# Routed experts: gate/up weights streamed per slot tile through a four-deep ring, and the hidden activation produced already transposed

A Trainium2 kernel in raw Bass, reviewed for correctness before it was run.

## The reference

~~~python
import numpy as np
import jax
import jax.numpy as jnp
def _softmax(x, axis=-1):
    return jax.nn.softmax(x, axis=axis)
def _gelu(x):
    return jax.nn.gelu(x, approximate=True)
def _silu(x):
    return jax.nn.silu(x)
def _sigmoid(x):
    return jax.nn.sigmoid(x)
def _layernorm(x, axis=-1, eps=1e-05):
    m = jnp.mean(x, axis=axis, keepdims=True)
    v = jnp.var(x, axis=axis, keepdims=True)
    return (x - m) / jnp.sqrt(v + eps)
def _scatter_add(tgt, idx, src, axis=0):
    return tgt.at[idx].add(src)
def _segment_sum(src, seg, n):
    return jax.ops.segment_sum(src, seg, n)
kernel_name = 'mk_macaron_d1_jaxref_r8_b718cc'
def setup_inputs(seed: int=0):
    np.random.seed(seed)
    _w = jnp.asarray
    def _L0_attn_setup():
        import jax, jax.numpy as jnp
        import numpy as np
        import math
        D_MODEL = 128
        N_HEADS = 16
        D_HEAD = D_MODEL // N_HEADS
        MAX_SEQ_LEN = 256
        BASE = 10000.0
        def _rope_tables(L):
            pos = jnp.arange(L, dtype=jnp.float32)[:, None]
            freqs = jnp.exp(-math.log(BASE) * jnp.arange(0, D_HEAD, 2, dtype=jnp.float32) / D_HEAD)
            angles = pos * freqs
            return (jnp.sin(angles), jnp.cos(angles))
        def _apply_rope(x, sin, cos):
            s = sin[None, :, None, :]
            c = cos[None, :, None, :]
            x_even, x_odd = (x[..., ::2], x[..., 1::2])
            rot_even = x_even * c - x_odd * s
            rot_odd = x_even * s + x_odd * c
            return jnp.stack([rot_even, rot_odd], axis=-1).reshape(x.shape)
        key = jax.random.key(seed)
        k0, k1, k2, k3, k4 = jax.random.split(key, 5)
        B, L = (2, 256)
        scale = 1.0 / math.sqrt(D_MODEL)
        return {'x': jax.random.normal(k0, (B, L, D_MODEL), dtype=jnp.float32), 'W_q': jax.random.normal(k1, (D_MODEL, D_MODEL), dtype=jnp.float32) * scale, 'W_k': jax.random.normal(k2, (D_MODEL, D_MODEL), dtype=jnp.float32) * scale, 'W_v': jax.random.normal(k3, (D_MODEL, D_MODEL), dtype=jnp.float32) * scale, 'W_o': jax.random.normal(k4, (D_MODEL, D_MODEL), dtype=jnp.float32) * scale}
    _L0_attn_in = _L0_attn_setup()
    def _L0_ffn_setup():
        import jax, jax.numpy as jnp
        import numpy as np
        B, S, H, F, E = (1, 256, 128, 256, 8)
        def _swiglu(x, wg, wu, wd):
            return jax.nn.silu(x @ wg.T) * (x @ wu.T) @ wd.T
        key = jax.random.key(seed)
        ks = jax.random.split(key, 8)
        sc = 1.0 / np.sqrt(H)
        scf = 1.0 / np.sqrt(F)
        return {'hidden_states': jax.random.normal(ks[0], (B, S, H), jnp.float32), 'gate_w': jax.random.normal(ks[1], (E, H), jnp.float32) * sc, 'shared_gate': jax.random.normal(ks[2], (F, H), jnp.float32) * sc, 'shared_up': jax.random.normal(ks[3], (F, H), jnp.float32) * sc, 'shared_down': jax.random.normal(ks[4], (H, F), jnp.float32) * scf, 'r_gate': jax.random.normal(ks[5], (E, F, H), jnp.float32) * sc, 'r_up': jax.random.normal(ks[6], (E, F, H), jnp.float32) * sc, 'r_down': jax.random.normal(ks[7], (E, H, F), jnp.float32) * scf}
    _L0_ffn_in = _L0_ffn_setup()
    _d = {'L0_attn_x': _L0_attn_in['x'], 'L0_attn_W_q': _L0_attn_in['W_q'], 'L0_attn_W_k': _L0_attn_in['W_k'], 'L0_attn_W_v': _L0_attn_in['W_v'], 'L0_attn_W_o': _L0_attn_in['W_o'], 'L0_ffn_gate_w': _L0_ffn_in['gate_w'], 'L0_ffn_shared_gate': _L0_ffn_in['shared_gate'], 'L0_ffn_shared_up': _L0_ffn_in['shared_up'], 'L0_ffn_shared_down': _L0_ffn_in['shared_down'], 'L0_ffn_r_gate': _L0_ffn_in['r_gate'], 'L0_ffn_r_up': _L0_ffn_in['r_up'], 'L0_ffn_r_down': _L0_ffn_in['r_down']}
    _x0 = _d['L0_attn_x']
    _d['L0_attn_x'] = jax.random.normal(jax.random.fold_in(jax.random.key(seed), 1), (8, 256, 128), dtype=_x0.dtype)
    del _x0
    return _d
def reference(L0_attn_x, L0_attn_W_q, L0_attn_W_k, L0_attn_W_v, L0_attn_W_o, L0_ffn_gate_w, L0_ffn_shared_gate, L0_ffn_shared_up, L0_ffn_shared_down, L0_ffn_r_gate, L0_ffn_r_up, L0_ffn_r_down):
    def _L0_attn_ref(x, W_q, W_k, W_v, W_o):
        import jax, jax.numpy as jnp
        import numpy as np
        import math
        D_MODEL = 128
        N_HEADS = 16
        D_HEAD = D_MODEL // N_HEADS
        MAX_SEQ_LEN = 256
        BASE = 10000.0
        def _rope_tables(L):
            pos = jnp.arange(L, dtype=jnp.float32)[:, None]
            freqs = jnp.exp(-math.log(BASE) * jnp.arange(0, D_HEAD, 2, dtype=jnp.float32) / D_HEAD)
            angles = pos * freqs
            return (jnp.sin(angles), jnp.cos(angles))
        def _apply_rope(x, sin, cos):
            s = sin[None, :, None, :]
            c = cos[None, :, None, :]
            x_even, x_odd = (x[..., ::2], x[..., 1::2])
            rot_even = x_even * c - x_odd * s
            rot_odd = x_even * s + x_odd * c
            return jnp.stack([rot_even, rot_odd], axis=-1).reshape(x.shape)
        B, L, _ = x.shape
        sin, cos = _rope_tables(L)
        q = (x @ W_q.T).reshape(B, L, N_HEADS, D_HEAD)
        k = (x @ W_k.T).reshape(B, L, N_HEADS, D_HEAD)
        v = (x @ W_v.T).reshape(B, L, N_HEADS, D_HEAD)
        q = _apply_rope(q, sin, cos)
        k = _apply_rope(k, sin, cos)
        scores = jnp.einsum('blhd,bshd->bhls', q, k) / math.sqrt(D_HEAD)
        weights = jax.nn.softmax(scores, axis=-1)
        out = jnp.einsum('bhls,bshd->blhd', weights, v).reshape(B, L, D_MODEL)
        return out @ W_o.T
    def _L0_ffn_ref(hidden_states, gate_w, shared_gate, shared_up, shared_down, r_gate, r_up, r_down):
        import jax, jax.numpy as jnp
        import numpy as np
        B, S, H, F, E = (1, 256, 128, 256, 8)
        def _swiglu(x, wg, wu, wd):
            return jax.nn.silu(x @ wg.T) * (x @ wu.T) @ wd.T
        b, s, h = hidden_states.shape
        x = hidden_states.reshape(-1, h)
        shared_out = _swiglu(x, shared_gate, shared_up, shared_down)
        logits = x @ gate_w.T
        top_id = jnp.argmax(logits, axis=-1)
        score = jax.nn.sigmoid(jnp.max(logits, axis=-1))
        xs = x * score[:, None]
        def body(acc, ws):
            wg, wu, wd, e = ws
            xe = jnp.where((top_id == e)[:, None], xs, 0.0)
            return (acc + _swiglu(xe, wg, wu, wd), None)
        acc0 = jnp.zeros_like(x)
        routed_out, _ = jax.lax.scan(body, acc0, (r_gate, r_up, r_down, jnp.arange(E)))
        return (shared_out + routed_out).reshape(b, s, h)
    x = L0_attn_x
    x = x + 0.5 * _L0_ffn_ref(_layernorm(x, axis=-1), L0_ffn_gate_w, L0_ffn_shared_gate, L0_ffn_shared_up, L0_ffn_shared_down, L0_ffn_r_gate, L0_ffn_r_up, L0_ffn_r_down)
    x = x + _L0_attn_ref(_layernorm(x, axis=-1), L0_attn_W_q, L0_attn_W_k, L0_attn_W_v, L0_attn_W_o)
    x = x + 0.5 * _L0_ffn_ref(_layernorm(x, axis=-1), L0_ffn_gate_w, L0_ffn_shared_gate, L0_ffn_shared_up, L0_ffn_shared_down, L0_ffn_r_gate, L0_ffn_r_up, L0_ffn_r_down)
    return x
_drawn_inputs = setup_inputs
def setup_inputs(seed=0):
    import zlib
    import numpy as np
    out = dict(_drawn_inputs(seed))
    spreads = {}
    factors = {}
    for name, (base, spread) in spreads.items():
        noise = np.random.default_rng([zlib.crc32(name.encode()), seed]).standard_normal(out[name].shape)
        drawn = base * np.exp(spread * noise) if base else spread * noise
        out[name] = jnp.asarray(drawn.astype(out[name].dtype))
    for name, factor in factors.items():
        out[name] = (out[name] * factor).astype(out[name].dtype)
    return out
~~~

## The kernel before

This version passed the check below.

Parts that the change does not touch are left out, as marked.

~~~python
from contextlib import ExitStack
import concourse.bass as bass
from concourse import mybir
from concourse.alu_op_type import AluOpType as ALU
import numpy as np
ACT = mybir.ActivationFunctionType
AX = mybir.AxisListType
F32 = mybir.dt.float32
BF16 = mybir.dt.bfloat16
I32 = mybir.dt.int32
U32 = mybir.dt.uint32
P = 128
D = 128
B, L = 8, 256
H, DH = 16, 8
F = 256
E = 8
N = B * L
TILES = N // P
CHUNK = 4
CHUNKS = TILES // CHUNK
SLOT_TILES = TILES + E - 1
LOAD = 4
LOADS = -(-SLOT_TILES // LOAD)
ROW = D + 1
EPS = 1e-5
KROWS = 64
MCOL = 6 * DH
QUADS = H // 4
def build(nc, x_in, wqkv_in, wo_in, wgate_in, shgu_in, shdn_in, rgu_in, rdn_in, tab_in, tabb_in, out):
    ctx = ExitStack()
    with ctx:
        def sb(name, shape, dt):
            return ctx.enter_context(nc.sbuf_tensor(name, shape, dt))
        def sem(name):
            return ctx.enter_context(nc.semaphore(name))
        def sems(name, n):
            return [sem(f"{name}{i}") for i in range(n)]
        x = sb("x", [P, TILES, D], F32)
        wqkv = sb("wqkv", [D, 3 * D], F32)
        wo = sb("wo", [D, D], F32)
        wgate = sb("wgate", [D, 32], F32)
        shgu = sb("shgu", [D, 2 * F], F32)
        shdn = sb("shdn", [P, 2, D], F32)
        rgu = sb("rgu", [D, E * 2 * F], F32)
        rdn = sb("rdn", [P, E * 2 * D], F32)
        tab = sb("tab", [P, TAB_COLS], F32)
        tabb = sb("tabb", [P, TABB_COLS], BF16)
        ident = tab[:, 0:P]
        cos = tab[:, P:P + 2 * DH].rearrange("p (t n) -> p t n", t=2)
        sin = tab[:, P + 2 * DH:P + 4 * DH].rearrange("p (t n) -> p t n", t=2)
        o = P + 4 * DH
        steps128 = tab[:, o:o + 16]
        before = tab[:, o + 16:o + 80].rearrange("p (e f) -> p e f", e=E)
        eminus8 = tab[:, o + 80:o + 88]
        tile_no = tab[:, o + 88:o + 88 + SLOT_TILES]
        token_no = tab[:, o + 88 + SLOT_TILES:o + 88 + SLOT_TILES + TILES]
        spare_no = tab[:, o + 88 + SLOT_TILES + TILES:TAB_COLS]
        identb = tabb[:, 0:P]
        upper = tabb[:, P:2 * P]
# ... lines 61 to 80 left out
        estart128 = sb("estart128", [P, E], F32)
        eend = sb("eend", [P, E], F32)
        slot8 = sb("slot8", [P, TILES, E], F32)
        slotf = sb("slotf", [P, TILES], F32)
        slot = sb("slot", [P, TILES], U32)
        ended = sb("ended", [1, SLOT_TILES, E], F32)
        expertf = sb("expertf", [1, SLOT_TILES], F32)
        expert = sb("expert", [1, SLOT_TILES], I32)
        xs = sb("xs", [P, TILES, ROW], F32)
        sgate = sb("sgate", [P, 2, 512], F32)
        sh = sb("sh", [P, 2, 2, 512], F32)
        xg = sb("xg", [P, SLOT_TILES, ROW], F32)
        spare = sb("spare", [P, SLOT_TILES], I32)
        xgT = sb("xgT", [P, 2, P], F32)
        rsg = sb("rsg", [P, 2, F], F32)
        rh = sb("rh", [P, 2, F], F32)
        rhT = sb("rhT", [P, 2, 2, P], F32)
        ys = sb("ys", [P, SLOT_TILES, D], F32)
        yg = xs[:, :, 0:D]
        xs_dram = nc.dram_tensor("xs_sorted", (SLOT_TILES * P, ROW), F32, kind="Internal").ap()
        xs_slots = xs_dram.rearrange("(j p) d -> p j d", p=P)
        y_dram = nc.dram_tensor("y_by_token", (N + SLOT_TILES * P, D), F32, kind="Internal").ap()
        stats2 = sb("stats2", [P, 2, 6], F32)
        meanvar2 = sb("meanvar2", [P, 2, 2, 2], F32)
        rstd2 = sb("rstd2", [P, 2, 2], F32)
        xn2 = sb("xn2", [P, 2, 2, D], F32)
        xnT2 = sb("xnT2", [D, 2, L], F32)
        rc = sb("rc", [P, 2, 2 * D], F32)
        rs = sb("rs", [P, 2, 2 * D], F32)
        rot = sb("rot", [P, 2, 2 * D], F32)
        rem = sb("rem", [P, 2, 2 * D], F32)
        parts = [sb(f"parts{u}", [P, 2, 2, H, KROWS], BF16) for u in range(2)]
# ... lines 113 to 122 left out
        oT = sb("oT", [D, L], F32)
        bank = [ctx.enter_context(nc.psum_tensor(f"bank{i}", [P, 512], F32)) for i in range(8)]
        work, sbank, stbank, pvbank = bank[0:2], bank[2:4], bank[4:7], bank[7]
        x_loaded = sems("x_loaded", CHUNKS)
        gate_loaded = sem("gate_loaded")
        tab_loaded, shw_loaded, rw_loaded, aw_loaded = (sem(n) for n in ("tab_loaded", "shw_loaded", "rw_loaded", "aw_loaded"))
        consts_set, slots_set, slots_cleared = sem("consts_set"), sem("slots_set"), sem("slots_cleared")
        ln_stats, ln_rstd, xn_ready = sem("ln_stats"), sem("ln_rstd"), sem("xn_ready")
        xT_filled, xT_copied = sem("xT_filled"), sem("xT_copied")
        lgT_filled, lgT_copied, lg_filled, lg_copied = (sem(n) for n in ("lgT_filled", "lgT_copied", "lg_filled", "lg_copied"))
        top_ready, tanh_ready, score_ready, onehot_ready = (sem(n) for n in ("top_ready", "tanh_ready", "score_ready", "onehot_ready"))
        rank_filled, slot_ready, xs_ready, scattered = (sem(n) for n in ("rank_filled", "slot_ready", "xs_ready", "scattered"))
        expert_ready = sem("expert_ready")
        sg_filled, su_filled, ssilu, sh_ready, sy_filled, sy_added = (sem(n) for n in ("sg_filled", "su_filled", "ssilu", "sh_ready", "sy_filled", "sy_added"))
        xg_loaded = sems("xg_loaded", LOADS)
        gT_filled, gT_copied, gu_filled, rsilu, rh_ready = (sem(n) for n in ("gT_filled", "gT_copied", "gu_filled", "rsilu", "rh_ready"))
        hT_filled, hT_copied, ry_filled, ys_ready = (sem(n) for n in ("hT_filled", "hT_copied", "ry_filled", "ys_ready"))
        y_scattered, y_loaded = sem("y_scattered"), sems("y_loaded", CHUNKS)
        ffn_added, out_stored = sem("ffn_added"), sem("out_stored")
        waited = sem("waited")
        dve_step, pool_step = sem("dve_step"), sem("pool_step")
        uses = ["back", "qa", "ka", "mb", "oT", "wo", "xT", "qb", "kb", "ma"]
        lag = dict(back=-1, qa=1, ka=1, mb=0, oT=-1, wo=-1, xT=3, qb=1, kb=1, ma=1)
        filled = {n: sem("filled_" + n) for n in uses + ["qkv0", "qkv1"]}
        emptied = {n: sem("emptied_" + n) for n in uses + ["qkv0", "qkv1"]}
        a_stats, a_rstd, a_xn = sem("a_stats"), sem("a_rstd"), sem("a_xn")
        roped, rotated, part1, rem_ready, part2, part3, vx_ready = (sem(n) for n in ("roped", "rotated", "part1", "rem_ready", "part2", "part3", "vx_ready"))
        s_filled, s_reduced, m_split = sem("s_filled"), sem("s_reduced"), sem("m_split")
        st_filled, exp_done, pv_done, pv_copied = sem("st_filled"), sem("exp_done"), sem("pv_done"), sem("pv_copied")
        o_ready = sem("o_ready")
        def wait_apart(eng, s, value):
            eng.wait_ge(s, value)
# ... lines 155 to 169 left out
        PAR = 2
        FIRST_LOOPED, END_LOOPED = 2, B - 3 - (B - 3 - 2) % PAR
# ... lines 172 to 181 left out
        HH = H // 2
        EARLY_TURNED = ((0, 2), (0, 4), (1, 2))
# ... lines 184 to 203 left out
                turn(j, j % 2, lambda d, j=j: 0 <= j + d < SLOT_TILES)
        block = ctx.enter_context(nc.Block())
        @block.sync
        def _(sp):
            xv = x_in.rearrange("(c i p) d -> c p i d", p=P, i=CHUNK)
            sp.dma_start(x[:, 0:CHUNK, :], xv[0]).then_inc(x_loaded[0], 16)
            sp.dma_start(tab[:], tab_in).then_inc(tab_loaded, 16)
            sp.dma_start(tabb[:], tabb_in).then_inc(tab_loaded, 16)
            sp.dma_start(wgate[:], wgate_in).then_inc(gate_loaded, 16)
            for c in range(1, CHUNKS):
                sp.dma_start(x[:, c * CHUNK:(c + 1) * CHUNK, :], xv[c]).then_inc(x_loaded[c], 16)
            sp.dma_start(shgu[:], shgu_in).then_inc(shw_loaded, 16)
            sp.dma_start(shdn[:], shdn_in).then_inc(shw_loaded, 16)
            sp.wait_ge(slots_set, 1)
            sp.dma_start(xs_slots, xg[:]).then_inc(slots_cleared, 16)
            sp.dma_start(rgu[:], rgu_in).then_inc(rw_loaded, 16)
            sp.dma_start(rdn[:], rdn_in).then_inc(rw_loaded, 16)
            sp.dma_start(wqkv[:], wqkv_in).then_inc(aw_loaded, 16)
            sp.dma_start(wo[:], wo_in).then_inc(aw_loaded, 16)
            for n in range(2):
                sp.wait_ge(scattered, 16 * TILES * (n + 1))
                for k in range(LOADS):
                    j0, j1 = k * LOAD, min((k + 1) * LOAD, SLOT_TILES)
                    sp.dma_start(xg[:, j0:j1, :], xs_slots[:, j0:j1, :]).then_inc(xg_loaded[k], 16)
                if n == 0:
                    for k in range(LOADS):
                        sp.wait_ge(xg_loaded[k], 16)
                    sp.dma_start(xs_slots[:, :, D:ROW].bitcast(I32), spare[:].unsqueeze(2), allow_slow_non_contiguous=True).then_inc(slots_cleared, 16)
                sp.wait_ge(y_scattered, 16 * SLOT_TILES * (n + 1))
                yv = y_dram[0:N, :].rearrange("(c i p) d -> c p i d", p=P, i=CHUNK)
                for c in range(CHUNKS):
                    sp.dma_start(yg[:, c * CHUNK:(c + 1) * CHUNK, :], yv[c]).then_inc(y_loaded[c], 16)
            ov = out.rearrange("(c i p) d -> c p i d", p=P, i=CHUNK)
            for c in range(CHUNKS):
                sp.wait_ge(ffn_added, TILES + (c + 1) * CHUNK)
                sp.dma_start(ov[c], x[:, c * CHUNK:(c + 1) * CHUNK, :]).then_inc(out_stored, 16)
            sp.wait_ge(out_stored, 16 * CHUNKS)
        @block.gpsimd
        def _(pool):
            g = nc.gpsimd
            st = Steps(pool, pool_step)
            g.memset(neghalf[:], -0.5).then_inc(consts_set, 1)
            pool.wait_ge(consts_set, 1)
            def ffn_rstd(n, c):
# ... lines 248 to 259 left out
            def scatter_results(n):
                for j in range(SLOT_TILES):
                    pool.wait_ge(xg_loaded[j // LOAD], 16 * (n + 1))
                    pool.wait_ge(ys_ready, n * SLOT_TILES + j + 1)
                    g.indirect_dma_start(
                        y_dram, bass.IndirectOffsetOnAxis(ap=xg[:, j, D:ROW].bitcast(U32), axis=0), ys[:, j, :], None,
# ... lines 266 to 347 left out
        def _(act):
            a = nc.scalar
            def copy_chunk(n, c):
                act.wait_ge(xT_filled, n * CHUNKS + c + 1)
                a.copy(xnT[:, c * 512:(c + 1) * 512], bank[2 + c % 2][:]).then_inc(xT_copied, 1)
            def ffn(n):
                for c in range(CHUNKS - 1 if n else 0, CHUNKS):
                    copy_chunk(n, c)
                def silu(c):
                    act.wait_ge(sg_filled, n * CHUNKS + c + 1)
                    if n * CHUNKS + c:
                        act.wait_ge(sh_ready, n * CHUNKS + c)
                    for k in range(2):
                        ins = a.activation(sgate[:, k, :], bank[2 + k][:], ACT.Silu)
                        ins.then_inc(ssilu, 1)
                act.wait_ge(top_ready, n + 1)
                a.activation(tanh_half[:], top[:], ACT.Tanh, scale=0.5).then_inc(tanh_ready, 1)
                act.wait_ge(score_ready, n + 1)
                for i in range(TILES):
                    a.activation(xs[:, i, 0:D], xn[:, i, :], ACT.Copy, scale=score[:, i:i + 1]).then_inc(xs_ready, 1)
                    if i == 3:
                        silu(0)
                for c in range(1, CHUNKS):
                    silu(c)
                r = n * SLOT_TILES
                def copy_gT(j):
                    act.wait_ge(gT_filled, r + j + 1)
                    a.copy(xgT[:, j % 2, :], bank[j % 2][:, 0:P]).then_inc(gT_copied, 1)
                def turn(j, u, has):
                    if has(1):
                        act.wait_ge(gu_filled, r + j + 2)
                        if r + j + 1 >= 2:
                            act.wait_ge(rh_ready, r + j)
                        a.activation(rsg[:, 1 - u, :], bank[3 - u][:, 0:F], ACT.Silu).then_inc(rsilu, 1)
                    if has(3):
                        copy_gT(j + 3)
                    if has(0):
                        act.wait_ge(hT_filled, r + j + 1)
                        if r + j >= 2:
                            act.wait_ge(ry_filled, r + j - 1)
                        a.copy(rhT[:, u, :, :].rearrange("p k s -> p (k s)"), bank[4 + u][:, 0:2 * P]).then_inc(hT_copied, 1)
                copy_gT(0)
                copy_gT(1)
                routed(turn)
            def turn(T):
                i, u, v = T.i, T.u, T.v
                def exponentials(h):
                    act.wait_ge(st_filled, 16 * i + h + 1)
                    if T.from_(1) or h >= 8:
                        act.wait_ge(pv_done, 4 * i + (h // 4 - 1))
                    a.activation(probs[:, h % 8, :], stbank[st_bank(u, h)][:], ACT.Exp, scale=float(DH) ** -0.5).then_inc(exp_done, 1)
                def copy_keys(half):
                    name = ("ka", "kb")[half]
                    act.wait_ge(filled[name], i + 2)
                    src = work[uses.index(name) % 2][:].bitcast(BF16).rearrange("p (r s) -> p r s", r=4)
                    for k in range(2):
                        ins = a.copy(kT[v][64 * k:64 * k + 64, 4 * half:4 * half + 4, k, :], src[64 * k:64 * k + 64])
                    ins.then_inc(emptied[name], 1)
                def part(t, rows, src, into, ready, done):
                    act.wait_ge(ready, 2 * (i + 2) + t + 1)
                    if ready is rotated and T.from_(0):
                        act.wait_ge(filled["mb"], i + 1)
                    for q in range(2):
                        part_of = src[:, t, q * D:(q + 1) * D].rearrange("p (h d) -> p h d", h=H)
                        dst = parts[u][:, t, q, :, 0:MCOL].rearrange("p h (s d) -> p h s d", s=6)[:, :, into[q], :]
                        ins = a.copy(dst, part_of.unsqueeze(2).to_broadcast([P, H, rows, DH]))
                    ins.then_inc(done, 1)
                first = lambda t: part(t, 3, rot, (slice(0, 6, 2), slice(1, 4)), rotated, part1)
                second = lambda t: part(t, 2, rem, (slice(1, 6, 4), slice(4, 6)), rem_ready, part2)
                for half in range(2):
                    for s_ in range(HH):
                        if T.e:
                            exponentials(HH * half + s_)
                        if (half, s_) == (0, 1) and T.f:
                            act.wait_ge(pv_done, 4 * i)
                            a.copy(pvs[:].rearrange("p f s -> p (f s)"), pvbank[:]).then_inc(pv_copied, 1)
                        if (half, s_) == (1, 2) and T.f:
                            act.wait_ge(filled["oT"], i)
                            a.copy(oT[:], work[0][:, 0:L]).then_inc(emptied["oT"], 1)
                        if (half, s_) == (1, 7) and T.nx:
                            act.wait_ge(filled["xT"], i + 4)
                            a.copy(xnT2[:, v, :], work[0][:, 0:L]).then_inc(emptied["xT"], 1)
                        if not T.looped and i == B and (half, s_) in EARLY_TURNED:
                            copy_chunk(1, EARLY_TURNED.index((half, s_)))
# ... lines 432 to 438 left out
                    if T.m:
                        copy_keys(half)
            act.wait_ge(consts_set, 1)
            a.activation(table_use[:, 0:1], neghalf[:, 0:1], ACT.Tanh)
            ffn(0)
# ... lines 444 to 447 left out
        def _(dve):
            v_ = nc.vector
            st = Steps(dve, dve_step)
            def normalise(o_, x_, mv, r_):
                return v_.tensor_scalar(o_, x_, mv, r_, ALU.subtract, ALU.mult)
            def moments(n, c):
                if n == 0:
                    dve.wait_ge(x_loaded[c], 16)
                else:
                    dve.wait_ge(emptied["wo"], 2 * c + 2)
                for i in range(c * CHUNK, (c + 1) * CHUNK):
                    ins = v_.bn_stats(stats[:, i, :], x[:, i, :])
# ... lines 460 to 463 left out
            def normalise_chunk(n, c):
                dve.wait_ge(ln_rstd, n * CHUNKS + c + 1)
                for i in range(c * CHUNK, (c + 1) * CHUNK):
                    ins = normalise(xn[:, i, :], x[:, i, :], meanvar[:, i, 0:1], rstd[:, i:i + 1])
                    ins.then_inc(xn_ready, 1)
            def ffn(n):
# ... lines 470 to 474 left out
                normalise_chunk(n, CHUNKS - 1)
                dve.wait_ge(lgT_filled, n + 1)
                v_.tensor_copy(lgT[:], bank[7][:]).then_inc(lgT_copied, 1)
                dve.wait_ge(lg_filled, n + 1)
                src = bank[0][:].rearrange("p (c g k) -> p g c k", c=4, g=4)[:, :, :, 0:E]
                st.link(v_.tensor_copy(lg[:].rearrange("p (g c) e -> p g c e", g=4), src))
                lg_all = lambda a_: a_[:].unsqueeze(2).to_broadcast([P, TILES, E])
                v_.tensor_reduce(top[:], lg[:], AX.X, ALU.max).then_inc(top_ready, 1)
                dve.wait_ge(top_ready, n + 1)
                st.link(v_.tensor_tensor(is_top[:], lg[:], lg_all(top), ALU.is_equal))
                em8 = eminus8.unsqueeze(1).to_broadcast([P, TILES, E])
# ... lines 486 to 488 left out
                v_.tensor_copy(onehotb[:], onehot[:]).then_inc(onehot_ready, 1)
                dve.wait_ge(tanh_ready, n + 1)
                v_.tensor_scalar(score[:], tanh_half[:], 0.5, 0.5, ALU.mult, ALU.add).then_inc(score_ready, 1)
                def shared_hidden(c):
                    k0 = n * CHUNKS + c
                    dve.wait_ge(ssilu, 2 * k0 + 2)
                    if k0 >= 2:
                        dve.wait_ge(sy_filled, k0 - 1)
                    for k in range(2):
                        dve.wait_ge(su_filled, 2 * k0 + k + 1)
                        ins = v_.tensor_tensor(sh[:, c % 2, k, :], sgate[:, k, :], bank[4 + k][:], ALU.mult)
                    ins.then_inc(sh_ready, 1)
                def shared_add(c):
                    dve.wait_ge(sy_filled, n * CHUNKS + c + 1)
                    s = slice(c * CHUNK, (c + 1) * CHUNK)
                    xc = x[:, s, :].rearrange("p i d -> p (i d)")
                    v_.scalar_tensor_tensor(out=xc, in0=bank[6][:], scalar=0.5, in1=xc, op0=ALU.mult, op1=ALU.add).then_inc(sy_added, 1)
                dve.wait_ge(rank_filled, n + 1)
                rank = bank[7][:, 0:(TILES + 1) * E].rearrange("p (i e) -> p i e", e=E)
                st.link(v_.tensor_tensor(over[:], rank[:, TILES, :].unsqueeze(2).to_broadcast([P, E, 16]),
                                         steps128.unsqueeze(1).to_broadcast([P, E, 16]), ALU.is_gt))
                st.link(v_.tensor_reduce(etiles[:], over[:], AX.X, ALU.add))
                st.link(v_.tensor_tensor(etb[:], before, etiles[:].unsqueeze(1).to_broadcast([P, E, E]), ALU.mult))
                st.link(v_.tensor_reduce(estart128[:], etb[:], AX.X, ALU.add))
                st.link(v_.tensor_tensor(slot8[:], rank[:, 0:TILES, :], estart128[:].unsqueeze(1).to_broadcast([P, TILES, E]), ALU.add))
                st.link(v_.tensor_tensor(slot8[:], slot8[:], onehot[:], ALU.mult))
                st.link(v_.tensor_reduce(slotf[:], slot8[:], AX.X, ALU.add))
                v_.tensor_copy(slot[:], slotf[:]).then_inc(slot_ready, 1)
                st.link(v_.scalar_tensor_tensor(out=eend[:], in0=estart128[:], scalar=1.0 / P, in1=etiles[:], op0=ALU.mult, op1=ALU.add))
                st.link(v_.tensor_tensor(ended[:], eend[0:1, :].unsqueeze(1).to_broadcast([1, SLOT_TILES, E]),
                                         tile_no[0:1, :].unsqueeze(2).to_broadcast([1, SLOT_TILES, E]), ALU.is_le))
                st.link(v_.tensor_reduce(expertf[:], ended[:], AX.X, ALU.add))
                st.link(v_.tensor_scalar(expertf[:], expertf[:], float(E - 1), None, ALU.min))
                v_.tensor_copy(expert[:], expertf[:]).then_inc(expert_ready, 1)
                shared_hidden(0)
                for c in range(1, CHUNKS):
                    shared_add(c - 1)
                    shared_hidden(c)
                shared_add(CHUNKS - 1)
                r = n * SLOT_TILES
                def turn(j, u, has):
                    if has(1):
                        dve.wait_ge(rsilu, r + j + 2)
                        if r + j >= 1:
                            dve.wait_ge(hT_filled, r + j)
                        v_.tensor_tensor(rh[:, 1 - u, :], rsg[:, 1 - u, :], bank[3 - u][:, F:2 * F], ALU.mult).then_inc(rh_ready, 1)
                    if has(-1):
                        dve.wait_ge(ry_filled, r + j)
                        v_.tensor_copy(ys[:, j - 1, :], bank[6 + (1 - u)][:, 0:D]).then_inc(ys_ready, 1)
                routed(turn)
                if n:
                    add_experts(n, 0, TILES)
            def add_experts(n, i0, i1):
                if i0 == 0:
                    dve.wait_ge(sy_added, CHUNKS * (n + 1))
                while i0 < i1:
                    i = min(i1, (i0 // CHUNK + 1) * CHUNK)
                    dve.wait_ge(y_loaded[i0 // CHUNK], 16 * (n + 1))
                    v_.scalar_tensor_tensor(out=x[:, i0:i, :], in0=yg[:, i0:i, :], scalar=0.5, in1=x[:, i0:i, :],
                                            op0=ALU.mult, op1=ALU.add).then_inc(ffn_added, i - i0)
                    i0 = i
            def turn(T):
                i, u, v = T.i, T.u, T.v
                def copy_queries(name):
                    w, seq = (u, i) if name == "mb" else (v, i + 1)
                    h0 = 0 if name[1] == "a" else 4
                    dve.wait_ge(filled[name], seq + 1)
                    v_.tensor_copy(qT[w][:, h0:h0 + 4, :].rearrange("p r s -> p (r s)"),
                                   work[uses.index(name) % 2][:].bitcast(BF16)).then_inc(emptied[name], 1)
                def maxima(half, k):
                    w, h0, unit = (u, HH, 2 * i + 1) if half == 0 else (v, 0, 2 * i + 2)
                    dve.wait_ge(s_filled, 8 * unit + k + 1)
                    pair, t = k // 2, k % 2
                    v_.tensor_reduce(negmax[:, w, t, h0 + 2 * pair:h0 + 2 * pair + 2], sbank[k % 2][:].rearrange("p (a s) -> p a s", a=2),
                                     AX.X, ALU.max, negate=True).then_inc(s_reduced, 1)
                def rope(t):
                    name = f"qkv{t}"
                    dve.wait_ge(filled[name], i + 3)
                    if T.from_(-1):
                        dve.wait_ge(rotated, 2 * (i + 1) + t + 1)
                    qk = sbank[t][:, 0:2 * D]
                    heads = lambda a_: a_.rearrange("p (h d) -> p h d", d=DH)
# ... lines 571 to 577 left out
                    if T.from_(0):
                        dve.wait_ge(vx_ready, i + 1)
                    v_.tensor_copy(vstage[:, u, t, :], sbank[t][:, 2 * D:3 * D]).then_inc(emptied[name], 1)
                def tile(t, w=1):
# ... lines 582 to 584 left out
                def moments_of(k, w):
                    dve.wait_ge(ffn_added, 2 * (i + k) + 2)
                    for t in range(2):
                        ins = v_.bn_stats(stats2[:, t, :], tile(2 * (i + k) + t))
# ... lines 589 to 594 left out
                def divide():
                    dve.wait_ge(filled["back"], i)
                    bk = work[uses.index("back") % 2][:]
                    st.link(v_.reciprocal(rden[:], bk.rearrange("p (x c) -> p x c", x=16)[:, :, 16:18]))
# ... lines 599 to 605 left out
                for half in range(2):
                    for s_ in range(HH):
# ... lines 608 to 611 left out
                        if (half, s_) == (1, 2) and T.nx:
                            dve.wait_ge(a_rstd, i + 4)
                            for t in range(2):
                                ins = normalise(xn2[:, v, t, :], tile(2 * (i + 3) + t), meanvar2[:, v, t, 0:1], rstd2[:, v, t:t + 1])
                                ins.then_inc(a_xn, 1)
                        if (half, s_) == (1, 6) and T.f:
                            dve.wait_ge(filled["wo"], i)
                            v_.tensor_tensor(tile(2 * (i - 1), 2), work[1][:, 0:L], tile(2 * (i - 1), 2), ALU.add).then_inc(emptied["wo"], 1)
                    if T.m:
# ... lines 621 to 637 left out
            moments(0, 0)
            dve.wait_ge(tab_loaded, 32)
            v_.tensor_copy(xg[:, :, D].bitcast(I32), spare_no).then_inc(slots_set, 1)
            v_.tensor_copy(spare[:], spare_no)
# ... lines 642 to 646 left out
        def _(pe):
            t_ = nc.tensor
            def mm(o_, l, r, start=True, stop=True, **k):
                return t_.matmul(o_, l, r, start=start, stop=stop, **k)
            def turn_chunk(n, c):
# ... lines 652 to 662 left out
            def ffn(n):
# ... lines 664 to 686 left out
                def shared_up(c):
# ... lines 688 to 690 left out
                    for k in range(2):
                        mm(bank[4 + k][:], shgu[:, F + k * P:F + (k + 1) * P], xnT[:, c * 512:(c + 1) * 512]).then_inc(su_filled, 1)
                def shared_down(c):
                    k0 = n * CHUNKS + c
# ... lines 695 to 705 left out
                pe.wait_ge(onehot_ready, n + 1)
                rank = bank[7][:, 0:(TILES + 1) * E]
                oh = onehotb[:]
                mm(rank[:, 0:TILES * E], upper, oh.rearrange("p i e -> p (i e)"), stop=False, skip_group_check=True)
                for i in range(TILES):
                    w = TILES - i
                    ins = mm(rank[:, (i + 1) * E:].rearrange("p (i e) -> p i e", e=E), onesb,
                             oh[:, i:i + 1, :].to_broadcast([P, w, E]), start=False, stop=(i == TILES - 1), skip_group_check=True)
                ins.then_inc(rank_filled, 1)
                shared_gate(0, [1])
                shared_up(0)
                for c in range(1, CHUNKS):
                    shared_gate(c)
                    shared_down(c - 1)
                    shared_up(c)
                    if c == 2:
                        pe.wait_ge(expert_ready, n + 1)
                        pe.load(expert_regs, expert[0:1, :])
                        experts = [t_.snap(r_, min_val=0, max_val=E - 1) for r_ in expert_regs]
                shared_down(CHUNKS - 1)
                r = n * SLOT_TILES
                if n == 0:
                    pe.wait_ge(rw_loaded, 32)
                def turn_g(j):
                    if j % LOAD == 0 or j < 2:
                        pe.wait_ge(xg_loaded[j // LOAD], 16 * (n + 1))
                    if r + j >= 2:
                        pe.wait_ge(gT_copied, r + j - 1)
                    t_.transpose(bank[j % 2][:, 0:P], xg[:, j, 0:D], ident).then_inc(gT_filled, 1)
                def turn(j, u, has):
                    if has(1):
                        pe.wait_ge(gT_copied, r + j + 2)
                        if r + j >= 1:
                            pe.wait_ge(rh_ready, r + j)
                        mm(bank[3 - u][:], xgT[:, 1 - u, :], rgu[:, bass.ds(experts[j + 1] * (2 * F), 2 * F)]).then_inc(gu_filled, 1)
                    if has(3):
                        turn_g(j + 3)
                    if has(0):
                        pe.wait_ge(rh_ready, r + j + 1)
                        for k in range(2):
                            ins = t_.transpose(bank[4 + u][:, k * P:(k + 1) * P], rh[:, u, k * P:(k + 1) * P], ident)
                        ins.then_inc(hT_filled, 1)
                    if has(-1):
                        v = 1 - u
                        pe.wait_ge(hT_copied, r + j)
                        if r + j >= 3:
                            pe.wait_ge(ys_ready, r + j - 2)
                        for k in range(2):
                            ins = mm(bank[6 + v][:, 0:D], rhT[:, v, k, :], rdn[:, bass.ds(experts[j - 1] * (2 * D) + k * D, D)], start=(k == 0), stop=(k == 1))
                        ins.then_inc(ry_filled, 1)
                turn_g(0)
                turn_g(1)
                routed(turn)
            def turn(T):
                i, u, v = T.i, T.u, T.v
                def work_bank(name):
                    at = uses.index(name)
                    for back in range(2, 3 * len(uses), 2):
                        before_ = uses[(at - back) % len(uses)]
                        seq = i - (back - at + len(uses) - 1) // len(uses) + lag[before_]
                        if T.looped or 0 <= seq < B:
                            pe.wait_ge(emptied[before_], seq + 1)
                            break
                    return work[at % 2]
                def turn_parts(name):
# ... lines 771 to 773 left out
                    for pair in range(4):
                        for t in range(2):
                            h = h0 + 2 * pair
                            at = (2 * pair + t) * P
                            ins = t_.transpose(to[:, at:at + P], parts[w][:, t, q, h:h + 2, :].rearrange("p a c -> p (a c)"), identb)
                    ins.then_inc(filled[name], 1)
                def scores(half, k):
# ... lines 781 to 814 left out
                def project(t):
                    if t == 0:
                        pe.wait_ge(emptied["xT"], i + 3)
                    if T.e:
                        pe.wait_ge(s_reduced, 16 * (i + 1))
                    mm(sbank[t][:, 0:3 * D], xnT2[:, u, t * P:(t + 1) * P], wqkv[:]).then_inc(filled[f"qkv{t}"], 1)
                for half in range(2):
                    for s_ in range(HH):
# ... lines 823 to 849 left out
                        if (half, s_) == (1, 6) and T.nx:
                            w = work_bank("xT")
                            pe.wait_ge(a_xn, 2 * (i + 3) + 2)
                            for t in range(2):
                                ins = t_.transpose(w[:, t * P:(t + 1) * P], xn2[:, v, t, :], ident)
                            ins.then_inc(filled["xT"], 1)
                    if T.m:
# ... lines 857 to 860 left out
                    if T.e:
                        values(2 * half + 1, 0)
                        if half == 0:
                            values(2 * half + 1, 1)
                    if (T.m if half else T.e):
                        pe.wait_ge(m_split, 2 * i + half + 2)
                        turn_parts(("mb", "ma")[half])
                    if T.e and half:
                        values(2 * half + 1, 1)
                    if half == 0 and T.pr:
                        project(0)
                        project(1)
            expert_regs = [pe.alloc_register(f"expert{k}") for k in range(SLOT_TILES)]
            ffn(0)
            pe.wait_ge(aw_loaded, 32)
            for s_ in (gT_copied, rh_ready, hT_copied, ys_ready):
                pe.wait_ge(s_, SLOT_TILES)
            attention(pe, turn)
            ffn(1)
TAB_COLS = P + 4 * DH + 88 + 2 * SLOT_TILES + TILES
TABB_COLS = 3 * P
def tables():
    f = np.float32
    freqs = np.exp((-np.log(10000.0)).astype(f) * np.arange(0, DH, 2, dtype=f) / f(DH)).astype(f)
    angle = (np.arange(L, dtype=f)[:, None] * freqs).astype(f)
    by_tile = lambda a: a.reshape(2, P, DH).transpose(1, 0, 2).reshape(P, 2 * DH)
    cos = by_tile(np.repeat(np.cos(angle), 2, axis=1))
    sin = by_tile(np.stack([-np.sin(angle), np.sin(angle)], axis=-1))
    row = lambda a: np.tile(np.asarray(a, f).reshape(1, -1), (P, 1))
    tab = np.concatenate([np.eye(P, dtype=f), cos, sin, row(np.arange(16) * P), row(np.tril(np.full((E, E), P), -1)),
                          row(np.arange(E) - E), row(np.arange(SLOT_TILES)),
# ... lines 892 to 894 left out
def kernel(L0_attn_x, L0_attn_W_q, L0_attn_W_k, L0_attn_W_v, L0_attn_W_o, L0_ffn_gate_w, L0_ffn_shared_gate,
# ... lines 896 to 918 left out
    aps = [nc.dram_tensor("in_" + k, v.shape, mybir.dt.from_np(v.dtype), kind="ExternalInput").ap() for k, v in arrays.items()]
    out = nc.dram_tensor("out_x", (N, D), F32, kind="ExternalOutput").ap()
# ... lines 921 to 924 left out
~~~

## The change

The routed gate/up weights no longer sit whole in SBUF. SP reads the expert indices into registers and streams each slot tile's 2F columns into a ring of `WEIGHTS = 4` buffers. The gate/up product makes the weights the stationary operand and `xgT` the moving one, so the hidden activation comes out with features on partitions. It feeds the down projection directly, which removes two PE transposes and one ACT copy per tile. Separate `g_filled` and `up_filled` semaphores let Silu start as soon as the gate half is ready.

~~~diff
--- before.py
+++ after.py
@@ -21,8 +21,9 @@
 CHUNKS = TILES // CHUNK
 SLOT_TILES = TILES + E - 1
 LOAD = 4
 LOADS = -(-SLOT_TILES // LOAD)
+WEIGHTS = 4
 ROW = D + 1
 EPS = 1e-5
 KROWS = 64
 MCOL = 6 * DH
@@ -41,9 +42,9 @@
         wo = sb("wo", [D, D], F32)
         wgate = sb("wgate", [D, 32], F32)
         shgu = sb("shgu", [D, 2 * F], F32)
         shdn = sb("shdn", [P, 2, D], F32)
-        rgu = sb("rgu", [D, E * 2 * F], F32)
+        rgu = sb("rgu", [D, WEIGHTS, 2 * F], F32)
         rdn = sb("rdn", [P, E * 2 * D], F32)
         tab = sb("tab", [P, TAB_COLS], F32)
         tabb = sb("tabb", [P, TABB_COLS], BF16)
         ident = tab[:, 0:P]
@@ -92,10 +93,9 @@
         xg = sb("xg", [P, SLOT_TILES, ROW], F32)
         spare = sb("spare", [P, SLOT_TILES], I32)
         xgT = sb("xgT", [P, 2, P], F32)
         rsg = sb("rsg", [P, 2, F], F32)
-        rh = sb("rh", [P, 2, F], F32)
-        rhT = sb("rhT", [P, 2, 2, P], F32)
+        rhT = sb("rhT", [P, 2, F], F32)
         ys = sb("ys", [P, SLOT_TILES, D], F32)
         yg = xs[:, :, 0:D]
         xs_dram = nc.dram_tensor("xs_sorted", (SLOT_TILES * P, ROW), F32, kind="Internal").ap()
         xs_slots = xs_dram.rearrange("(j p) d -> p j d", p=P)
@@ -134,10 +134,12 @@
         rank_filled, slot_ready, xs_ready, scattered = (sem(n) for n in ("rank_filled", "slot_ready", "xs_ready", "scattered"))
         expert_ready = sem("expert_ready")
         sg_filled, su_filled, ssilu, sh_ready, sy_filled, sy_added = (sem(n) for n in ("sg_filled", "su_filled", "ssilu", "sh_ready", "sy_filled", "sy_added"))
         xg_loaded = sems("xg_loaded", LOADS)
-        gT_filled, gT_copied, gu_filled, rsilu, rh_ready = (sem(n) for n in ("gT_filled", "gT_copied", "gu_filled", "rsilu", "rh_ready"))
-        hT_filled, hT_copied, ry_filled, ys_ready = (sem(n) for n in ("hT_filled", "hT_copied", "ry_filled", "ys_ready"))
+        gT_filled, gT_copied, g_filled, up_filled, rsilu, hT_ready = (
+            sem(n) for n in ("gT_filled", "gT_copied", "g_filled", "up_filled", "rsilu", "hT_ready"))
+        ry_filled, ys_ready = sem("ry_filled"), sem("ys_ready")
+        gu_loaded = sems("gu_loaded", WEIGHTS)
         y_scattered, y_loaded = sem("y_scattered"), sems("y_loaded", CHUNKS)
         ffn_added, out_stored = sem("ffn_added"), sem("out_stored")
         waited = sem("waited")
         dve_step, pool_step = sem("dve_step"), sem("pool_step")
@@ -215,21 +217,33 @@
             sp.dma_start(shgu[:], shgu_in).then_inc(shw_loaded, 16)
             sp.dma_start(shdn[:], shdn_in).then_inc(shw_loaded, 16)
             sp.wait_ge(slots_set, 1)
             sp.dma_start(xs_slots, xg[:]).then_inc(slots_cleared, 16)
-            sp.dma_start(rgu[:], rgu_in).then_inc(rw_loaded, 16)
             sp.dma_start(rdn[:], rdn_in).then_inc(rw_loaded, 16)
             sp.dma_start(wqkv[:], wqkv_in).then_inc(aw_loaded, 16)
             sp.dma_start(wo[:], wo_in).then_inc(aw_loaded, 16)
+            expert_regs = [sp.alloc_register(f"sp_expert{k}") for k in range(SLOT_TILES)]
             for n in range(2):
+                sp.wait_ge(expert_ready, n + 1)
+                sp.load(expert_regs, expert[0:1, :])
+                experts = [nc.sync.snap(r_, min_val=0, max_val=E - 1) for r_ in expert_regs]
+                def load_gate_up(j):
+                    g = n * SLOT_TILES + j
+                    if g >= WEIGHTS:
+                        sp.wait_ge(up_filled, g - WEIGHTS + 1)
+                    sp.dma_start(rgu[:, g % WEIGHTS, :], rgu_in[:, bass.ds(experts[j] * (2 * F), 2 * F)]).then_inc(gu_loaded[g % WEIGHTS], 16)
+                for j in range(WEIGHTS):
+                    load_gate_up(j)
                 sp.wait_ge(scattered, 16 * TILES * (n + 1))
                 for k in range(LOADS):
                     j0, j1 = k * LOAD, min((k + 1) * LOAD, SLOT_TILES)
                     sp.dma_start(xg[:, j0:j1, :], xs_slots[:, j0:j1, :]).then_inc(xg_loaded[k], 16)
                 if n == 0:
                     for k in range(LOADS):
                         sp.wait_ge(xg_loaded[k], 16)
                     sp.dma_start(xs_slots[:, :, D:ROW].bitcast(I32), spare[:].unsqueeze(2), allow_slow_non_contiguous=True).then_inc(slots_cleared, 16)
+                for j in range(WEIGHTS, SLOT_TILES):
+                    load_gate_up(j)
                 sp.wait_ge(y_scattered, 16 * SLOT_TILES * (n + 1))
                 yv = y_dram[0:N, :].rearrange("(c i p) d -> c p i d", p=P, i=CHUNK)
                 for c in range(CHUNKS):
                     sp.dma_start(yg[:, c * CHUNK:(c + 1) * CHUNK, :], yv[c]).then_inc(y_loaded[c], 16)
@@ -374,19 +388,14 @@
                     act.wait_ge(gT_filled, r + j + 1)
                     a.copy(xgT[:, j % 2, :], bank[j % 2][:, 0:P]).then_inc(gT_copied, 1)
                 def turn(j, u, has):
                     if has(1):
-                        act.wait_ge(gu_filled, r + j + 2)
+                        act.wait_ge(g_filled, r + j + 2)
                         if r + j + 1 >= 2:
-                            act.wait_ge(rh_ready, r + j)
+                            act.wait_ge(hT_ready, r + j)
                         a.activation(rsg[:, 1 - u, :], bank[3 - u][:, 0:F], ACT.Silu).then_inc(rsilu, 1)
                     if has(3):
                         copy_gT(j + 3)
-                    if has(0):
-                        act.wait_ge(hT_filled, r + j + 1)
-                        if r + j >= 2:
-                            act.wait_ge(ry_filled, r + j - 1)
-                        a.copy(rhT[:, u, :, :].rearrange("p k s -> p (k s)"), bank[4 + u][:, 0:2 * P]).then_inc(hT_copied, 1)
                 copy_gT(0)
                 copy_gT(1)
                 routed(turn)
             def turn(T):
@@ -528,11 +537,12 @@
                 r = n * SLOT_TILES
                 def turn(j, u, has):
                     if has(1):
                         dve.wait_ge(rsilu, r + j + 2)
+                        dve.wait_ge(up_filled, r + j + 2)
                         if r + j >= 1:
-                            dve.wait_ge(hT_filled, r + j)
-                        v_.tensor_tensor(rh[:, 1 - u, :], rsg[:, 1 - u, :], bank[3 - u][:, F:2 * F], ALU.mult).then_inc(rh_ready, 1)
+                            dve.wait_ge(ry_filled, r + j)
+                        v_.tensor_tensor(rhT[:, 1 - u, :], rsg[:, 1 - u, :], bank[3 - u][:, F:2 * F], ALU.mult).then_inc(hT_ready, 1)
                     if has(-1):
                         dve.wait_ge(ry_filled, r + j)
                         v_.tensor_copy(ys[:, j - 1, :], bank[6 + (1 - u)][:, 0:D]).then_inc(ys_ready, 1)
                 routed(turn)
@@ -724,9 +734,9 @@
                         experts = [t_.snap(r_, min_val=0, max_val=E - 1) for r_ in expert_regs]
                 shared_down(CHUNKS - 1)
                 r = n * SLOT_TILES
                 if n == 0:
-                    pe.wait_ge(rw_loaded, 32)
+                    pe.wait_ge(rw_loaded, 16)
                 def turn_g(j):
                     if j % LOAD == 0 or j < 2:
                         pe.wait_ge(xg_loaded[j // LOAD], 16 * (n + 1))
                     if r + j >= 2:
@@ -735,24 +745,24 @@
                 def turn(j, u, has):
                     if has(1):
                         pe.wait_ge(gT_copied, r + j + 2)
                         if r + j >= 1:
-                            pe.wait_ge(rh_ready, r + j)
-                        mm(bank[3 - u][:], xgT[:, 1 - u, :], rgu[:, bass.ds(experts[j + 1] * (2 * F), 2 * F)]).then_inc(gu_filled, 1)
+                            pe.wait_ge(hT_ready, r + j)
+                        g = r + j + 1
+                        pe.wait_ge(gu_loaded[g % WEIGHTS], 16 * (g // WEIGHTS + 1))
+                        for k in range(4):
+                            ins = mm(bank[3 - u][:, k * P:(k + 1) * P], rgu[:, g % WEIGHTS, k * P:(k + 1) * P], xgT[:, 1 - u, :])
+                            if k == 1:
+                                ins.then_inc(g_filled, 1)
+                        ins.then_inc(up_filled, 1)
                     if has(3):
                         turn_g(j + 3)
                     if has(0):
-                        pe.wait_ge(rh_ready, r + j + 1)
+                        pe.wait_ge(hT_ready, r + j + 1)
+                        if r + j >= 2:
+                            pe.wait_ge(ys_ready, r + j - 1)
                         for k in range(2):
-                            ins = t_.transpose(bank[4 + u][:, k * P:(k + 1) * P], rh[:, u, k * P:(k + 1) * P], ident)
-                        ins.then_inc(hT_filled, 1)
-                    if has(-1):
-                        v = 1 - u
-                        pe.wait_ge(hT_copied, r + j)
-                        if r + j >= 3:
-                            pe.wait_ge(ys_ready, r + j - 2)
-                        for k in range(2):
-                            ins = mm(bank[6 + v][:, 0:D], rhT[:, v, k, :], rdn[:, bass.ds(experts[j - 1] * (2 * D) + k * D, D)], start=(k == 0), stop=(k == 1))
+                            ins = mm(bank[6 + u][:, 0:D], rhT[:, u, k * P:(k + 1) * P], rdn[:, bass.ds(experts[j] * (2 * D) + k * D, D)], start=(k == 0), stop=(k == 1))
                         ins.then_inc(ry_filled, 1)
                 turn_g(0)
                 turn_g(1)
                 routed(turn)
@@ -872,9 +882,9 @@
                         project(1)
             expert_regs = [pe.alloc_register(f"expert{k}") for k in range(SLOT_TILES)]
             ffn(0)
             pe.wait_ge(aw_loaded, 32)
-            for s_ in (gT_copied, rh_ready, hT_copied, ys_ready):
+            for s_ in (gT_copied, hT_ready, ys_ready):
                 pe.wait_ge(s_, SLOT_TILES)
             attention(pe, turn)
             ffn(1)
 TAB_COLS = P + 4 * DH + 88 + 2 * SLOT_TILES + TILES
~~~

## The check

The check is the build for the chip, then a run in the instruction-level simulator with its race detector on. The run must end, and the outputs must be finite and agree with the reference within bounds. The ways it can end:

A. it passes
B. a data race: two accesses to the same memory (SBUF, PSUM or DRAM) that nothing orders, a PSUM bank conflict among them
C. a semaphore race: a wait that different increments can meet, or an increment or clear that is not ordered with a wait and can change what the wait sees
D. deadlock or hang: instructions wait on each other for ever, whether the build finds the cycle, the simulator stops, or the run times out
E. NaN or inf turns up in an output or on the way
F. wrong values: finite, but they differ from the reference by more than the check allows
G. a read of memory that was never written or still holds another tile's data, or an access out of bounds
H. the build refuses the kernel: no space, an operand or instruction that the hardware rules do not allow, or a check of the builder such as low-precision accumulation
I. the chip stops the program with an error

## The review, before the run

**Gate/up PSUM bank: least trust.** For slot s = j+1, PE issues four matmuls into one bank, `bank[3 - u][:, k * P:(k + 1) * P]`. It signals `ins.then_inc(g_filled, 1)` at k == 1 and continues with k = 2, 3 in the same bank.

ACT wakes on `act.wait_ge(g_filled, r + j + 2)` and reads `bank[3 - u][:, 0:F]`. Its only other wait is `hT_ready, r + j`, which concerns an older tile.

On the first trip, j = -1, u = 1, the bank is `bank[2]` and ACT waits only for `g_filled >= 1`. PE is then free to write columns 256..511 on all 128 partitions. Nothing orders those two writes against the Silu read.

The bytes are disjoint, but the bank and all four quadrants are shared. The Trainium skill's "PSUM — Partial Sum Buffer" page says that a TensorE write and a ScalarE read on one bank and quadrant collide even at disjoint columns. It asks for semaphores by bank, not by address.

The old code signalled `gu_filled` only after its single matmul into the bank. The shared FFN, which also overlaps, places its halves in separate banks (`bank[2 + k]`, `bank[4 + k]`). DVE is safe here, since it waits for both `rsilu` and `up_filled`. Moving ACT's wait to `up_filled` would close the gap, as would a separate bank for up; banks 4 and 5 are now idle in the routed phase.

**Gate/up bank reuse.** PE waits `hT_ready, r + j`, which is slot j-1, the previous user of that bank. DVE's product follows Silu, so both readers are done. Safe.

**Weight ring.** For g = 23n + j, SP waits `up_filled >= g - 3`, meaning tile g-4 is consumed. PE waits `gu_loaded[g % 4] >= 16 * (g // 4 + 1)`. For g = 23 that is slot 3, value 96, and the sixth load of that slot is g = 23 (3, 7, 11, 15, 19, 23). PE's wait for g-4 precedes its `up_filled`, so no two DMAs on one semaphore are in flight together. Safe.

**SP order.** Four loads, then `scattered`, the xg loads and the remaining 19 weight loads. `expert_ready` does not depend on later SP work. The pass-0 y loads precede the pass-1 `expert_ready` wait. No cycle found.

**expert and registers.** DVE rewrites `expert` in pass 1 only after all pass-0 tiles, which needed SP's load first. The indices are clamped to 7, so 7·512 + 512 = 4096 is in bounds. The 23 registers plus `snap` mirror what PE already does. Dynamic DRAM addresses on SP are new and leave a small build risk.

**xgT.** `copy_gT(j + 3)` overwrites slot j+1's buffer after `gT_filled, r + j + 4`. PE signals that after all four matmuls of slot j+1. Safe.

**rsg and rhT.** ACT's `hT_ready, r + j` frees rsg. DVE's `ry_filled, r + j` frees rhT. At the pass boundary that wait asks only 22, but DVE already waited for 23 at the end of pass 0.

**Down banks 6 and 7.** PE waits `ys_ready, r + j - 1`, which is slot j-2. At r = 23, j = 0 this is 22, but PE waited for 23 before attention. For slot 0, `hT_ready` follows `shared_add(3)` on DVE, so bank 6 is free.

**Deadlock.** Down of slot j needs the slot j product, which needs ry of slot j-2, issued two trips earlier. It also needs ys of slot j-2, which DVE makes in trip j-1. The chain advances.

**Layout and numerics.** k = 0, 1 are the gate halves and k = 2, 3 the up halves, each [feature, token]. `rhT[:, u, k * P:(k + 1) * P]` is the lhsT the down projection wants. fp32 throughout. Each matmul starts and stops its own group on disjoint columns, so clearing the written-bits loses no data.

**Counts.** `rw_loaded` is now one DMA, and PE waits 16. The pre-attention waits on `gT_copied`, `hT_ready` and `ys_ready` cover the banks still in use.

What remains open is only whether the race detector judges PSUM by bank or by byte.

A 0.27, B 0.60, C 0.02, D 0.02, E 0.01, F 0.02, G 0.01, H 0.04, I 0.01

Forecast: B

## The result

The version failed with a data race.

~~~text
PsumBankConflict: PSUM bank conflict (core 0): Activation READ(bank2) and the earlier PE WRITE(bank2) both use PSUM bank 2, partitions 0-31, and nothing orders them: the earlier instruction is PE instruction #95 and engine Activation is only synchronized with PE instructions through #93. Two engines may not access one 2048-byte PSUM bank within the same 32-partition quadrant at the same time, reads included and whether or not their bytes overlap (here partitions 0-127 on PE and 0-127 on Activation): the bank is one single-ported RAM per partition and the hardware does not arbitrate. On trn2 the NEFF runs to completion and NRT reports TRAINIUM_NC_ERROR_TYPE_PSUM_COLLISION (NRT_EXEC_COMPLETED_WITH_ERR, code 1004), a colliding read can return corrupted data and a colliding Activation or DVE write is mostly dropped; measured for every pairing of a PE write, an Activation read or write and a DVE read or write in one block, clean across quadrants and across banks. Order the two with a semaphore wait, or put them on different banks. (neuron-cc's scheduler fences such pairs, in a pass concourse does not run; Tile serializes the accesses to each PSUM bank.)
Prior Instruction I-3438 :  PE Matmult out=[dt.float32@bank2_set+384:[[512, 128], [1, 128]]] in=[dt.float32@xgT_set:[[256, 128], [1, 128]], dt.float32@rgu_set+384:[[2048, 128], [1, 128]]] start_tensor_calc=True stop_tensor_calc=True tile_size=(128, 128) tile_position=(0, 0)  update:S[up_filled]++1
Current Instruction I-1275 : ACT Activation wait:S[g_filled]>=1 out=[dt.float32@rsg_set:[[512, 128], [1, 256]]] in=[dt.float32@bank2_set:[[512, 128], [1, 256]], 0, 1, 0] func=ActivationFunctionType.Silu  update:S[rsilu]++1
~~~

## The repair

A later version passed the same check. Against the failing version:

~~~diff
--- before.py
+++ after.py
@@ -535,19 +535,19 @@
                     shared_hidden(c)
                 shared_add(CHUNKS - 1)
                 r = n * SLOT_TILES
                 def turn(j, u, has):
                     if has(1):
                         dve.wait_ge(rsilu, r + j + 2)
                         dve.wait_ge(up_filled, r + j + 2)
                         if r + j >= 1:
                             dve.wait_ge(ry_filled, r + j)
-                        v_.tensor_tensor(rhT[:, 1 - u, :], rsg[:, 1 - u, :], bank[3 - u][:, F:2 * F], ALU.mult).then_inc(hT_ready, 1)
+                        v_.tensor_tensor(rhT[:, 1 - u, :], rsg[:, 1 - u, :], bank[5 - u][:, 0:F], ALU.mult).then_inc(hT_ready, 1)
                     if has(-1):
                         dve.wait_ge(ry_filled, r + j)
                         v_.tensor_copy(ys[:, j - 1, :], bank[6 + (1 - u)][:, 0:D]).then_inc(ys_ready, 1)
                 routed(turn)
                 if n:
                     add_experts(n, 0, TILES)
             def add_experts(n, i0, i1):
                 if i0 == 0:
                     dve.wait_ge(sy_added, CHUNKS * (n + 1))
@@ -744,19 +744,19 @@
                     t_.transpose(bank[j % 2][:, 0:P], xg[:, j, 0:D], ident).then_inc(gT_filled, 1)
                 def turn(j, u, has):
                     if has(1):
                         pe.wait_ge(gT_copied, r + j + 2)
                         if r + j >= 1:
                             pe.wait_ge(hT_ready, r + j)
                         g = r + j + 1
                         pe.wait_ge(gu_loaded[g % WEIGHTS], 16 * (g // WEIGHTS + 1))
                         for k in range(4):
-                            ins = mm(bank[3 - u][:, k * P:(k + 1) * P], rgu[:, g % WEIGHTS, k * P:(k + 1) * P], xgT[:, 1 - u, :])
+                            ins = mm(bank[3 - u + k // 2 * 2][:, k % 2 * P:(k % 2 + 1) * P], rgu[:, g % WEIGHTS, k * P:(k + 1) * P], xgT[:, 1 - u, :])
                             if k == 1:
                                 ins.then_inc(g_filled, 1)
                         ins.then_inc(up_filled, 1)
                     if has(3):
                         turn_g(j + 3)
                     if has(0):
                         pe.wait_ge(hT_ready, r + j + 1)
                         if r + j >= 2:
                             pe.wait_ge(ys_ready, r + j - 1)
~~~

## Which parts matter

Each of these was run through the same check:

- only the part of the repair at lines 544 to 544 (from `v_.tensor_tensor(rhT[:, 1 - u, :], rsg[:, 1 - u, :], bank[3 - u][:, F:`) of the failing version: failed with a data race, as before
- only the part of the repair at lines 753 to 753 (from `ins = mm(bank[3 - u][:, k * P:(k + 1) * P], rgu[:, g % WEIGHTS, k * P:`) of the failing version: gave wrong values ("output 0 (8, 256, 128): relative error 4.136e-01 (under 2e-2 is asked for); farthest at (0, 168, 76): 2.0000853538513184 for -1.3830336332321167")

## Why

**The fault.** The gate and up halves of one slot tile share one PSUM bank, and the reader of the gate half is released while PE may still be writing the up half.

PE issues four matmuls per slot:

`ins = mm(bank[3 - u][:, k * P:(k + 1) * P], rgu[:, g % WEIGHTS, k * P:(k + 1) * P], xgT[:, 1 - u, :])`

After the second one, `if k == 1:` raises `g_filled`. The matmuls for k = 2 and 3 then write columns 256 to 511 of the same bank.

ACT waits for `act.wait_ge(g_filled, r + j + 2)` and reads `bank[3 - u][:, 0:F]`, columns 0 to 255. Columns are disjoint, but the bank and all 128 partitions are the same.

**How the message arises.** The ACT instruction carries `wait:S[g_filled]>=1`, so r + j + 2 = 1, which means n = 0 and j = -1. Then u = j % 2 = 1 and the bank is `bank[2]`, as reported. On this trip `if r + j + 1 >= 2:` is false, so ACT has no further wait there.

The prior instruction writes `bank2_set+384`, reads `rgu_set+384` and updates `up_filled`. Offset 384 is 3 · 128, so it is the k = 3 matmul, PE #95. ACT is synchronised only through #93. If each matmul is one numbered instruction, #93 is k = 1, the one that raises `g_filled`. No wait that ACT makes before this read covers k = 2 or 3.

The old version raised `gu_filled` on the only matmul into the bank, so ACT had nothing left to overlap with. Splitting the signal without splitting the bank created the gap. DVE is not in it: it waits for both `rsilu` and `up_filled` before reading.

**The repair.** It keeps the early signal and separates the banks. `bank[3 - u + k // 2 * 2]` sends k = 0, 1 to bank 3 - u and k = 2, 3 to bank 5 - u, at columns `k % 2 * P`. Silu reads bank 2 or 3 while PE fills bank 4 or 5. The DVE product then reads `bank[5 - u][:, 0:F]`.

Banks 4 and 5 became free in the routed phase when the change removed the transposes of `rh`. Their reuse from one slot tile to the next but one is guarded by the `hT_ready, r + j` wait that already guarded banks 2 and 3.

**What the runs of the parts show.**

- The DVE line alone fails with the same race, because PE still writes both halves into one bank.
- The PE line alone gives wrong values, relative error 4.136e-01. No race stopped that run, so the PE line is what removes the conflict.
- In that run DVE reads `bank[3 - u][:, F:2 * F]`, which the routed matmuls no longer write. By the printed lines those columns keep finite results from an earlier use of the bank, probably the shared gate product.

So the PE line removes the race and the DVE line is the matching change of address. Both are needed. This is a cure: the accesses no longer share a bank, and nothing is hidden from the checker. The weight ring, the expert registers on SP and the transposed layout are untouched by the repair and pass with it.

**Another repair.** Making ACT wait for `up_filled, r + j + 2` should also order the pair, at the cost of the early Silu (not run). The evidence does not settle which is faster.

## On a chip

It could do harm on a chip. The Trainium skill's "PSUM — Partial Sum Buffer" page and the tool message both say that a PE write and an ACT read on one bank and quadrant collide even at disjoint bytes, that the read can return wrong data, and that the run completes with status 1004. This kernel was not run on a chip, so how often the two would overlap in time is not shown.

## The review in hindsight

The forecast was right and named the exact pair. The deciding step was counting matmuls after the signal: "PE is then free to write columns 256..511 on all 128 partitions. Nothing orders those two writes against the Silu read." It also derived bank 2 and `g_filled >= 1` for j = -1, which is what the tool printed. It saw that banks 4 and 5 had become idle, and the repair uses them.

It kept 0.27 on a pass because "What remains open is only whether the race detector judges PSUM by bank or by byte." That doubt was about the checker. The page it had already cited settles the hardware rule as bank and quadrant, so a race detector that follows the chip had to object.

Most of its other sections closed places whose buffers and waits the repaired version keeps unchanged and passes with, such as the weight ring, `rhT`, `xgT` and the register loads on SP.

## What to carry to other kernels

When a change splits one "filled" signal so that a reader can start early, list every write the producer still has to make after the early signal, and check which PSUM bank each goes to. Disjoint columns do not separate two engines; the Trainium skill's "PSUM — Partial Sum Buffer" page puts the rule at bank and 32-partition quadrant. Either put the early half and the late half in different banks (or different 32-partition quadrants), and check what else uses each of those banks and which wait guards its reuse, or order the reader and those late writes, for example by holding the reader until the last of those writes to the bank has completed. When a result moves to another bank, move its reader with it: here the producer's half of the move alone cleared the race and gave wrong values.
